# A change to a kernel

A Trainium2 kernel in raw Bass. Each change is traced through the code before it is run; then its result is given, and at the end why.

## The inputs

From the reference program:

~~~python
kernel_name = 'mk_seq_postln_d1_jaxref_r8_093476'
_drawn_inputs = setup_inputs
def setup_inputs(seed: int=0):
    np.random.seed(seed)
    _w = jnp.asarray
    def _L0_attn_setup():
        import jax, jax.numpy as jnp
        import numpy as np
        HIDDEN = 256
        HEADS = 16
        HEAD_DIM = HIDDEN // HEADS
        NEG = -10000000000.0
        key = jax.random.key(seed)
        k1, k2, k3 = jax.random.split(key, 3)
        x = jax.random.normal(k1, (2, 256, HIDDEN), dtype=jnp.float32)
        w_qkv = jax.random.normal(k2, (HIDDEN, 3 * HIDDEN), dtype=jnp.float32) / np.sqrt(HIDDEN)
        w_out = jax.random.normal(k3, (HIDDEN, HIDDEN), dtype=jnp.float32) / np.sqrt(HIDDEN)
        return {'x': x, 'w_qkv': w_qkv, 'w_out': w_out}
    _L0_attn_in = _L0_attn_setup()
    def _L0_ffn_setup():
        import jax, jax.numpy as jnp
        import numpy as np
        NUM_EXPERTS = 32
        TOP_K = 4
        HIDDEN = 256
        INTER = 96
        key = jax.random.key(seed)
        k1, k2, k3, k4 = jax.random.split(key, 4)
        hidden_states = jax.random.normal(k1, (4, 64, HIDDEN), dtype=jnp.float32)
        gate = jax.random.normal(k2, (HIDDEN, NUM_EXPERTS), dtype=jnp.float32) * 0.02
        gate_up_proj = jax.random.normal(k3, (NUM_EXPERTS, HIDDEN, 2 * INTER), dtype=jnp.float32) * 0.02
        down_proj = jax.random.normal(k4, (NUM_EXPERTS, INTER, HIDDEN), dtype=jnp.float32) * 0.02
        return {'hidden_states': hidden_states, 'gate': gate, 'gate_up_proj': gate_up_proj, 'down_proj': down_proj}
    _L0_ffn_in = _L0_ffn_setup()
    _d = {'L0_attn_x': _L0_attn_in['x'], 'L0_attn_w_qkv': _L0_attn_in['w_qkv'], 'L0_attn_w_out': _L0_attn_in['w_out'], 'L0_ffn_gate': _L0_ffn_in['gate'], 'L0_ffn_gate_up_proj': _L0_ffn_in['gate_up_proj'], 'L0_ffn_down_proj': _L0_ffn_in['down_proj']}
    _x0 = _d['L0_attn_x']
    _d['L0_attn_x'] = jax.random.normal(jax.random.fold_in(jax.random.key(seed), 1), (4, 512, 256), dtype=_x0.dtype)
    del _x0
    return _d
def setup_inputs(seed=0):
    import zlib
    import numpy as np
    out = dict(_drawn_inputs(seed))
    spreads = {}
    factors = {'L0_ffn_gate': 8.0, 'L0_ffn_gate_up_proj': 8.0, 'L0_ffn_down_proj': 8.0}
    for name, (base, spread) in spreads.items():
        noise = np.random.default_rng([zlib.crc32(name.encode()), seed]).standard_normal(out[name].shape)
        drawn = base * np.exp(spread * noise) if base else spread * noise
        out[name] = jnp.asarray(drawn.astype(out[name].dtype))
    for name, factor in factors.items():
        out[name] = (out[name] * factor).astype(out[name].dtype)
    return out
~~~

## The kernel

This version passes the check below. Parts that the changes do not touch are left out, as marked.

~~~python
from contextlib import ExitStack
import concourse.bass as bass
from concourse import mybir
ALU = mybir.AluOpType
ACT = mybir.ActivationFunctionType
AX = mybir.AxisListType
F32 = mybir.dt.float32
BF16 = mybir.dt.bfloat16
I32 = mybir.dt.int32
B, S, D = 4, 512, 256
H, HD = 16, 16
NE, FF = 32, 96
NT = B * S // 128
EPS = 1e-5
RG = 3
LAG = 4
NPT = 4
TOPK = 4
TILES = B * S * TOPK // 128 + NE - 1
CAP = B * S + 128
ROW = D + 4
NXG = 14
WROW = 4 * FF + D
PE_MASKED = 28
WEIGHTS = ((0, 3, 75), (3, 3, 80), (6, 3, 120), (9, 3, 125), (12, 3, 130), (15, 4, 142), (19, 3, 145), (22, 3, 160),
           (25, 3, 163), (28, 4, 165))
NY = 6
PADDING = 1 << 20
LN_EXP_SET = 6
PAIRS = 8 * B
SPLITS = ((0, 3, 0), (48, 2, 1), (80, 1, 2))
QUADS = PAIRS // 2
PV_TILES = [(0,), (1,), (3, 2)]
ACT_FILLS = range(20, 32)
TOGETHER = 8
CONSTS = ("ones", "idf1", "idf", "mneg0", "mneg", "idb", "low", "ui1", "ui", "iot", "jcol", "ds", "onef",
          "pad0", "pad", "xp0", "v1")
READY = {name: n + 1 for n, name in enumerate(CONSTS)}
MISC = ("xt", "qk", "v", "xg", "wot", "wog", "sendmax", "norm", "att", "proj", "place", "count", "ends", "table")
def make_plan():
    plan = [("inputs",), ("x", 1)]
    rows, placed = [], set()
    agenda = []
    def put(slot, *units):
        agenda.extend((slot, u) for u in units)
        agenda.sort(key=lambda entry: entry[0])
    def follow(slot, u):
# ... lines 48 to 67 left out
        elif u[0] == "route":
            assert all(r[1] >= u[1] or r[3] for r in rows), "weights of rows that are still to come"
    def run_slot(slot, most):
        due = [entry for entry in agenda if entry[0] <= slot]
        for entry in due:
            if entry[1][0] in MISC:
                if not most:
                    continue
                most -= 1
            agenda.remove(entry)
            follow(slot, entry[1])
# ... lines 79 to 104 left out
    for lo, n, slot in WEIGHTS:
# ... lines 106 to 135 left out
    plan += [("rows", B - 1, q, k) for q in range(2) for k in range(TOPK)]
    plan += [("fill", 0)]
    plan += [("count",), ("ends",), ("table",)]
    plan += [("rows", B - 1, q, k) for q in range(2, 4) for k in range(TOPK)]
    plan += [("fill", n) for n in range(ACT_FILLS[0], NE, 4)]
    return plan
class Steps:
    def __init__(self):
        self.n = 0
    def one(self):
        self.n += 1
        return 1
def build(nc, x, w_qkv, w_out, gate, gup, dwn, out):
    ctx = ExitStack()
    with ctx:
        def sb(name, shape, dt):
            return ctx.enter_context(nc.sbuf_tensor(name, shape, dt))
        def sem(name):
            return ctx.enter_context(nc.semaphore(name))
        base = (nc.sbuf_base + 63) // 64 * 64
        region = 159 * 1024
        sb("region", [128, (region + 64) // 4], F32)
        place = [base]
        def at(name, shape, dt):
            n = 2 if dt == BF16 else 4
            for d in shape[1:]:
                n *= d
            t = nc.alloc_sbuf_tensor_at(name, shape, dt, offset=place[0])
            place[0] += (n + 63) // 64 * 64
            assert place[0] <= base + region, (name, place[0] - base)
            return t
        X = sb("X", [128, NT, D], F32)
        GT = sb("GT", [128, 2, NE], F32)
        MX = sb("MX", [128, 4, 4, 4], F32)
        NM = sb("NM", [16, 2, 2, 128], BF16)
        ST = sb("ST", [128, NT, 6], F32)
        MV = sb("MV", [128, NT, 2], F32)
        RS = sb("RS", [128, NT], F32)
        RZ = sb("RZ", [128, NT], F32)
        VE = sb("VE", [128, NT], F32)
        idf = sb("idf", [128, 128], F32)
        idb = sb("idb", [128, 128], BF16)
        mneg = sb("mneg", [128, 2, 128], BF16)
        XL = sb("XL", [128, B, 4, NE], F32)
        CS = sb("CS", [128, NE], F32)
        WOT = sb("WOT", [128, 2, D], F32)
        XP = sb("XP", [128, 4, TOPK, ROW], F32)
        LG = sb("LG", [128, 4, NE], F32)
        T8 = sb("T8", [128, 4, 8], F32)
        IX = sb("IX", [128, 4, 8], mybir.dt.uint32)
        IE = sb("IE", [128, 16], F32)
        OH = sb("OH", [128, 16, NE], F32)
        MB = sb("MB", [128, NT, NE], BF16)
        POS = sb("POS", [128, 4, NE], F32)
        BASE = sb("BASE", [128, 2, NE], F32)
        RF = sb("RF", [128, 16], F32)
        RI = sb("RI", [128, 2, 16], I32)
        EW = sb("EW", [128, 4, TOPK], F32)
        SW = sb("SW", [128, 4], F32)
        DS = sb("DS", [128, NT * TOPK], I32)
        iot = sb("iot", [128, NE], F32)
        jcol = sb("jcol", [128, 1], F32)
        ones = sb("ones", [128, 128], BF16)
        low = sb("low", [128, 128], BF16)
        ui = sb("ui", [NE, 2 * NE], BF16)
        onef = sb("onef", [128, 128], F32)
        pad = sb("pad", [128, ROW], F32)
        NC = sb("NC", [NE, 1], F32)
        NI = sb("NI", [NE, 2], I32)
        NB = sb("NB", [NE, 128], BF16)
        EN = sb("EN", [128, 2 * NE], F32)
        JK = sb("JK", [128, 2, NE], F32)
        TF = sb("TF", [128, 6], F32)
        TI = sb("TI", [2, 128], I32)
        FI = sb("FI", [1, NE], I32)
        DM = sb("DM", [1, 1], F32)
        W = at("W", [128, NE * WROW], F32)
        w_end = place[0]
        place[0] = base + 6 * WROW * 4
        XT = at("XT", [128, 2, 2, S], F32)
        WQ = at("WQ", [128, 2, 3 * D], F32)
        PA = at("PA", [128, 2, 3, 512], BF16)
        RE = at("RE", [128, 2, 512], F32)
        QS, KS, V = [None] * RG, [None] * RG, [None] * 2
# ... lines 220 to 223 left out
        place[0] = max(place[0], w_end)
# ... lines 225 to 227 left out
        pt_at = place[0]
        PT = at("PT", [128, NPT, 5, 512], F32)
        AT = at("AT", [128, 2, 512], F32)
        AN = at("AN", [128, 4, D], F32)
        WO = at("WO", [128, 2, D + NE], F32)
        RAW = at("RAW", [128, 2, 512], F32)
        SM = at("SM", [128, 2, 16], F32)
        place[0] = pt_at
        XG = at("XG", [128, NXG, ROW], F32)
        XGT = at("XGT", [128, 2, 2, 128], F32)
        SG = at("SG", [128, 2, FF], F32)
        HH = at("HH", [128, 2, FF], F32)
        HT = at("HT", [FF, 2, 128], F32)
        Y = at("Y", [128, NY, D], F32)
        place[0] = base
        YL = at("YL", [128, NT // 2, 2, TOPK, D], F32)
        PS = ctx.enter_context(nc.psum_tensor("PS", [128, 8, 512], F32))
        SC = nc.dram_tensor("scratch_qk", [2, B, 2, 3, HD, 8, S], BF16)
        XS = nc.dram_tensor("scratch_slots", [NE * CAP + 128, ROW], F32)
        YK = nc.dram_tensor("scratch_y", [B * S * TOPK, D], F32)
# ... lines 248 to 250 left out
        ykr = YK[:, :].rearrange("(t p k) d -> p t k d", p=128, k=TOPK)
        plan = make_plan()
        rank = {}
        kinds = {}
# ... lines 255 to 269 left out
        consts = sem("consts")
        x_in = [sem(f"x_in{b}") for b in range(B)]
        wq_in, one_in, wo_in, gt_in, spare_in = (sem(n) for n in ("wq_in", "one_in", "wo_in", "gt_in", "spare_in"))
        w_in = sem("w_in")
# ... lines 274 to 283 left out
        top_diff, top_exp, top_mask = sem("top_diff"), sem("top_exp"), sem("top_mask")
        row_of, fill_at = sem("row_of"), sem("fill_at")
        xp_row, xp_weight, xp_index = sem("xp_row"), sem("xp_weight"), sem("xp_index")
        xs_out = [sem(f"xs_out{q}") for q in range(4)]
        fill_out = [sem(f"fill_out{n}") for n in range(NE)]
        tile_at = sem("tile_at")
        dve_step, act_step, pool_step = sem("dve_step"), sem("act_step"), sem("pool_step")
# ... lines 291 to 295 left out
        yk_out = [sem(f"yk_out{r}") for r in range(NY)]
# ... lines 297 to 299 left out
        def full(u):
            k, n = bank[u]
            return misc_full[k], n + 1
        def free(u):
            k, n = bank[u]
            return misc_free[k], n + 1
        def wait_misc(e, u):
            k, n = bank[u]
            if n:
                e.wait_ge(misc_free[k], n)
        def wait_const(e, *names):
            e.wait_ge(consts, max(READY[n] for n in names))
        def wait_st_group(e, g):
            if g >= 0:
                e.wait_ge(st_full, 20 * (g + 1))
        def wait_pv(e, p):
            if p >= 0:
                e.wait_ge(pv_full, p // 2 + 1)
        def wait_rows(e, b, q):
            if b:
                e.wait_ge(xs_out[q], 64 * b)
        def wait_all_rows(e):
            for q in range(4):
                e.wait_ge(xs_out[q], 64 * B)
        def pair_scores(u, h0, whole, both, two):
            if u < 2:
                return [(h0 + u, whole, 0)]
            if u < 4:
                return [(h0 + u - 2, both, 0), (h0 + u - 2, 3 - whole, 384)]
            return [(h0, two, 0), (h0 + 1, two, 256)]
        def row_values(engine, row):
            return nc.values_load_multi_w_load_instructions(
                row, engines=[engine], min_val=0, max_val=NE * CAP,
                skip_runtime_bounds_check_because="counts of rows and experts bound what the tables hold")[1]
        block = ctx.enter_context(nc.Block())
        @block.sync
        def _(e):
            slot = {}
            def load_tile(j):
                if j < NE:
                    e.wait_ge(fill_out[j], 16)
                if j >= NXG:
                    e.wait_ge(yk_out[(j - NXG) % NY], 16 * ((j - NXG) // NY + 1))
                if j % TOGETHER == 0:
                    slot.update(zip(range(j, j + TOGETHER),
                                    row_values(mybir.EngineType.SP, TI[0:1, j:min(j + TOGETHER, TILES)])))
                e.dma_start(XG[:, j % NXG, :], XS[bass.ds(slot[j], 128), :]).then_inc(xg_in[j % NXG], 16)
            for u in plan:
                kind, a = u[0], u[1:]
# ... lines 349 to 413 left out
                elif kind == "fill" and a[0] == 0:
                    e.wait_ge(fill_at, 1)
                    for n in range(0, ACT_FILLS[0], 4):
                        for q, v in enumerate(row_values(mybir.EngineType.SP, FI[0:1, n:n + 4])):
                            e.dma_start(XS[bass.ds(v, 128), :], pad[:, :]).then_inc(fill_out[n + q], 16)
            e.wait_ge(tile_at, 3)
            e.wait_ge(spare_in, 16)
            wait_all_rows(e)
            wait_pv(e, PAIRS - 1)
            for j in range(TILES):
# ... lines 424 to 434 left out
        def _(e):
            for u in plan:
# ... lines 437 to 600 left out
                elif kind == "ends":
                    wait_misc(e, u)
                    wait_const(e, "ui")
                    e.wait_ge(tile_at, 1)
                    e.matmul(PS[:, k, 0:2 * NE], NB[:, :], ui[:, :], start=True, stop=True).then_inc(done, 1)
                elif kind == "table":
# ... lines 607 to 610 left out
            def stage_a(j):
                if j >= 2:
                    e.wait_ge(xgt_out, j - 1)
                e.wait_ge(xg_in[j % NXG], 16 * (j // NXG + 1))
                for c in range(2):
                    t = e.transpose(PS[:, j % 2, 128 * c:128 * c + 128],
                                    XG[:, j % NXG, 128 * c:128 * c + 128], idf[:, :])
                t.then_inc(xgt_full, 1)
            def load_experts(j):
                reg.update(zip(range(j, j + TOGETHER),
                               nc.values_load_multi_w_load_instructions(
                                   TI[1:2, j:min(j + TOGETHER, TILES)], engines=[mybir.EngineType.PE], min_val=0,
                                   max_val=(NE - 1) * WROW,
                                   skip_runtime_bounds_check_because="an expert's number is kept below their count")[1]))
            def stage_b(j):
                if j >= 2:
                    e.wait_ge(hh_out, j - 1)
                e.wait_ge(xgt_out, j + 1)
                for c in range(2):
                    t = e.matmul(PS[:, 2 + j % 2, 0:2 * FF], XGT[:, j % 2, c, :],
                                 W[:, bass.ds(reg[j] + 2 * FF * c, 2 * FF)], start=(c == 0), stop=(c == 1))
                t.then_inc(gu_full, 1)
                if (j + 1) % TOGETHER == 0:
                    load_experts(j + 1)
            def stage_c(j):
                if j >= 2:
                    e.wait_ge(ht_out, j - 1)
                e.wait_ge(hh_out, j + 1)
                e.transpose(PS[0:FF, 4 + j % 2, 0:128], HH[:, j % 2, :], idf[:, :]).then_inc(ht_full, 1)
            def stage_d(j):
                if j >= 2:
                    e.wait_ge(y_out, j - 1)
                e.wait_ge(ht_out, j + 1)
                e.matmul(PS[:, 6 + j % 2, 0:D], HT[:, j % 2, :], W[0:FF, bass.ds(reg[j] + 4 * FF, D)],
                         start=True, stop=True).then_inc(y_full, 1)
            e.wait_ge(tile_at, 3)
            e.wait_ge(max_free, 5 * PAIRS)
            e.wait_ge(st_exp, 5 * PAIRS)
            e.wait_ge(raw_out, QUADS)
            load_experts(0)
            for i in range(TILES + 3):
                if i < TILES:
                    stage_a(i)
                if i == 1:
                    e.wait_ge(w_in, 48 * kinds["w"])
                if 0 <= i - 1 < TILES:
                    stage_b(i - 1)
                if 0 <= i - 2 < TILES:
                    stage_c(i - 2)
                if 0 <= i - 3:
                    stage_d(i - 3)
            e.wait_ge(hh_out, TILES)
            for n in range(NT // 2):
                k = n % 4
# ... lines 665 to 673 left out
        def _(e):
            step = Steps()
            def table_set():
                e.add_instruction(mybir.InstLoadActFuncSet(
                    name=nc.get_next_instruction_name(), engine=mybir.EngineType.Activation,
                    act_func_set_id=LN_EXP_SET, ins=[], outs=[]))
            def inverse_deviation(n, t, tiles):
                y = RS[:, t:t + tiles]
                e.wait_ge(ln_var, n)
                e.activation(y, VE[:, t:t + tiles], ACT.Ln).then_inc(act_step, step.one())
                e.wait_ge(act_step, step.n)
                e.activation(y, y, ACT.Exp, scale=-0.5).then_inc(ln_rs, 1)
            def scale_rows(n, t, tiles):
                e.wait_ge(ln_bias, n)
                for q in range(tiles):
                    e.activation(X[:, t + q, :], X[:, t + q, :], ACT.Identity, bias=RZ[:, t + q:t + q + 1],
                                 scale=RS[:, t + q:t + q + 1]).then_inc(ln_out, 1)
            table_set()
            for u in plan:
# ... lines 693 to 766 left out
                elif kind == "fill" and a[0] in ACT_FILLS:
                    n, = a
                    e.wait_ge(fill_at, 1)
                    wait_const(e, "pad")
                    for q, v in enumerate(row_values(mybir.EngineType.Activation, FI[0:1, n:n + 4])):
                        e.dma_start(XS[bass.ds(v, 128), :], pad[:, :]).then_inc(fill_out[n + q], 16)
            e.activation(DM[:, :], idf[0:1, 0:1], ACT.Silu)
            def stage_b(j):
                e.wait_ge(gu_full, j + 1)
                if j >= 2:
                    e.wait_ge(hh_out, j - 1)
                e.activation(SG[:, j % 2, :], PS[:, 2 + j % 2, 0:FF], ACT.Silu).then_inc(sg_out, 1)
            def stage_c(j):
                e.wait_ge(ht_full, j + 1)
                if j >= 2:
                    e.wait_ge(y_full, j - 1)
                e.activation(HT[:, j % 2, :], PS[0:FF, 4 + j % 2, 0:128], ACT.Copy).then_inc(ht_out, 1)
            def stage_d(j):
                e.wait_ge(y_full, j + 1)
                if j >= NY:
                    e.wait_ge(yk_out[j % NY], 16 * (j // NY))
                e.activation(Y[:, j % NY, :], PS[:, 6 + j % 2, 0:D], ACT.Copy).then_inc(y_out, 1)
            for i in range(TILES + 3):
                if 0 <= i - 1 < TILES:
                    stage_b(i - 1)
                if 0 <= i - 2 < TILES:
                    stage_c(i - 2)
                if 0 <= i - 3:
                    stage_d(i - 3)
# ... lines 796 to 802 left out
        def _(e):
            step = Steps()
            def variance(t, signal, value):
                e.wait_ge(signal, value)
                for q in range(2):
                    e.bn_stats(ST[:, t + q, :], X[:, t + q, :]).then_inc(dve_step, step.one())
                e.wait_ge(dve_step, step.n)
                for q in range(2):
                    e.bn_aggr(MV[:, t + q, :], ST[:, t + q, :]).then_inc(dve_step, step.one())
                e.wait_ge(dve_step, step.n)
                e.tensor_scalar(VE[:, t:t + 2], MV[:, t:t + 2, 1], EPS, None, ALU.add).then_inc(ln_var, 1)
# ... lines 814 to 830 left out
            for u in plan:
# ... lines 832 to 852 left out
                elif kind == "max":
# ... lines 854 to 856 left out
                    M = MX[:, s % 4, :, :]
# ... lines 858 to 982 left out
                elif kind == "count":
# ... lines 984 to 989 left out
                    e.tensor_copy(NC[:, 0:1], NI[:, 1:2]).then_inc(dve_step, step.one())
                    e.wait_ge(dve_step, step.n)
                    wait_const(e, "ui")
                    e.tensor_scalar(NB[:, :], ones[0:NE, :], NC[:, 0:1], None, ALU.mult).then_inc(tile_at, 1)
                elif kind == "ends":
                    e.wait_ge(*full(u))
                    e.tensor_copy(EN[:, :], PS[:, k, 0:2 * NE]).then_inc(done, 1)
                    e.wait_ge(*free(u))
                    wait_const(e, "onef")
                    e.scalar_tensor_tensor(out=JK[:, 0, :], in0=EN[:, 0:NE], scalar=jcol[:, 0:1], in1=onef[:, 0:NE],
                                           op0=ALU.is_le, op1=ALU.mult,
                                           accum_out=TF[:, 0:1]).then_inc(dve_step, step.one())
                    e.scalar_tensor_tensor(out=JK[:, 1, :], in0=EN[:, 0:NE], scalar=jcol[:, 0:1],
                                           in1=EN[:, NE:2 * NE], op0=ALU.is_le, op1=ALU.mult,
                                           accum_out=TF[:, 1:2]).then_inc(dve_step, step.one())
                    e.wait_ge(dve_step, step.n)
                    e.tensor_tensor(TF[:, 2:3], jcol[:, :], TF[:, 1:2], ALU.subtract).then_inc(dve_step, step.one())
                    e.tensor_scalar(TF[:, 3:4], TF[:, 0:1], float(NE), 128.0, ALU.is_lt,
                                    ALU.mult).then_inc(dve_step, step.one())
                    e.wait_ge(dve_step, step.n)
                    e.tensor_tensor(TF[:, 2:3], TF[:, 2:3], TF[:, 3:4], ALU.mult).then_inc(dve_step, step.one())
                    e.wait_ge(dve_step, step.n)
                    e.scalar_tensor_tensor(out=TF[:, 4:5], in0=TF[:, 0:1], scalar=float(CAP), in1=TF[:, 2:3],
                                           op0=ALU.mult, op1=ALU.add).then_inc(dve_step, step.one())
                    e.tensor_scalar(TF[:, 5:6], TF[:, 0:1], float(NE - 1), float(WROW), ALU.min,
                                    ALU.mult).then_inc(tile_at, 1)
                elif kind == "table":
                    e.wait_ge(*full(u))
                    e.tensor_copy(TI[:, :], PS[0:2, k, 0:128]).then_inc(tile_at, 1)
            def stage_a(j):
                e.wait_ge(xgt_full, j + 1)
                if j >= 2:
                    e.wait_ge(gu_full, j - 1)
                e.tensor_copy(XGT[:, j % 2, :, :].rearrange("p c n -> p (c n)"),
                              PS[:, j % 2, 0:256]).then_inc(xgt_out, 1)
            def stage_b(j):
                e.wait_ge(sg_out, j + 1)
                if j >= 2:
                    e.wait_ge(ht_full, j - 1)
                e.scalar_tensor_tensor(out=HH[:, j % 2, :], in0=PS[:, 2 + j % 2, FF:2 * FF],
                                       scalar=XG[:, j % NXG, D:D + 1], in1=SG[:, j % 2, :], op0=ALU.mult,
                                       op1=ALU.mult).then_inc(hh_out, 1)
            for i in range(TILES + 1):
                if i < TILES:
                    stage_a(i)
                if i:
                    stage_b(i - 1)
# ... lines 1037 to 1046 left out
        def _(e):
            def wait_const_before(name):
                e.wait_ge(consts, READY[name])
# ... lines 1050 to 1063 left out
            e.affine_select(out=ui[:, NE:2 * NE], in_=ones[0:NE, 0:NE], compare_op=ALU.is_equal, fill=0.0, base=0,
                            pattern=[[1, NE]], channel_multiplier=-1).then_inc(consts, 1)
            e.iota(iot[:, :], pattern=[[1, NE]], base=0, channel_multiplier=0,
                   allow_small_or_imprecise_dtypes=True).then_inc(consts, 1)
            e.iota(jcol[:, :], pattern=[[0, 1]], base=0, channel_multiplier=1,
                   allow_small_or_imprecise_dtypes=True).then_inc(consts, 1)
# ... lines 1070 to 1074 left out
            e.memset(pad[:, D + 1:D + 2].bitcast(I32), PADDING).then_inc(consts, 1)
            e.memset(XP[:, :, :, D + 2:ROW], 0.0).then_inc(consts, 1)
            e.memset(V[0][:, :, :, HD:2 * HD], 1.0)
            e.memset(V[1][:, :, :, HD:2 * HD], 1.0).then_inc(consts, 1)
# ... lines 1079 to 1107 left out
            for j in range(TILES):
                e.wait_ge(y_out, j + 1)
                e.indirect_dma_start(
                    out=YK[:, :], out_offset=bass.IndirectOffsetOnAxis(
                        ap=XG[:, j % NXG, D + 1:D + 2].bitcast(I32), axis=0),
                    in_=Y[:, j % NY, :], in_offset=None, bounds_check=B * S * TOPK - 1,
                    oob_is_err=False).then_inc(yk_out[j % NY], 16)
# ... lines 1115 to 1118 left out
_INS = ['L0_attn_x', 'L0_attn_w_qkv', 'L0_attn_w_out', 'L0_ffn_gate', 'L0_ffn_gate_up_proj', 'L0_ffn_down_proj']
def kernel(**inputs):
# ... lines 1121 to 1126 left out
    for name in _INS:
        a = _np.ascontiguousarray(inputs[name])
        arrays[f"in_{name}_dram"] = a
        args.append(nc.dram_tensor(f"in_{name}_dram", a.shape, _mybir.dt.from_np(a.dtype), kind="ExternalInput").ap())
    args.append(nc.dram_tensor("out_0_dram", (B, S, D), F32, kind="ExternalOutput").ap())
# ... lines 1132 to 1135 left out
~~~

## The check

Each version is built for the chip and then run in the instruction-level simulator with its race detector on. The run must end, and the outputs must be finite and agree with the reference within bounds. A version can fail by a data race, a semaphore race, a deadlock, NaN or inf, wrong values, a read of memory that it has not written, or a refusal by the build. The simulator fills memory that was never written with NaN and refuses most reads of bytes that still belong to an earlier tile. The race detector takes semaphore waits and drains, with what follows from them, as order. Queue order serves between TensorE's matmuls and transposes, except in the row-tile case below; on another engine it does not order a compute instruction's write after an earlier compute instruction's read, whatever the distance. It also counts as data races, when nothing orders them, two engines on one PSUM bank and 32-partition quadrant, reads included; two matmuls from different row tiles of one tiling mode into one bank and quadrant; and two Pool instructions in which different Q7 cores both read or both write the same 16 partitions, the cores being counted from each operand's start partition. A wait on an engine's compute instruction covers its earlier compute instructions. Most reads of SBUF or PSUM bytes last written under another tensor's name are refused, padding included.

## Change 1, to the kernel above

~~~diff
--- before.py
+++ after.py
@@ -19,24 +19,24 @@
 TILES = B * S * TOPK // 128 + NE - 1
 CAP = B * S + 128
 ROW = D + 4
-NXG = 14
+NXG = 24
 WROW = 4 * FF + D
 PE_MASKED = 28
 WEIGHTS = ((0, 3, 75), (3, 3, 80), (6, 3, 120), (9, 3, 125), (12, 3, 130), (15, 4, 142), (19, 3, 145), (22, 3, 160),
            (25, 3, 163), (28, 4, 165))
-NY = 6
-PADDING = 1 << 20
+NY = 24
 LN_EXP_SET = 6
 PAIRS = 8 * B
 SPLITS = ((0, 3, 0), (48, 2, 1), (80, 1, 2))
 QUADS = PAIRS // 2
 PV_TILES = [(0,), (1,), (3, 2)]
-ACT_FILLS = range(20, 32)
+EARLY = -(-((B - 1) * S * TOPK - 127 * NE) // 128)
 TOGETHER = 8
-CONSTS = ("ones", "idf1", "idf", "mneg0", "mneg", "idb", "low", "ui1", "ui", "iot", "jcol", "ds", "onef",
+CONSTS = ("ones", "idf1", "idf", "mneg0", "mneg", "idb", "low", "ui1", "ui2", "ui", "iot", "jcol", "ds", "onef",
           "pad0", "pad", "xp0", "v1")
 READY = {name: n + 1 for n, name in enumerate(CONSTS)}
-MISC = ("xt", "qk", "v", "xg", "wot", "wog", "sendmax", "norm", "att", "proj", "place", "count", "ends", "table")
+MISC = ("xt", "qk", "v", "xg", "wot", "wog", "sendmax", "norm", "att", "proj", "place", "count", "ends", "table",
+        "ecount", "eends", "etable")
 def make_plan():
     plan = [("inputs",), ("x", 1)]
     rows, placed = [], set()
@@ -65,6 +65,10 @@
             put(slot + (6 if u[1] == B - 2 else 5), ("place", u[1]))
         elif u[0] == "place":
             placed.add(u[1])
+            if u[1] == B - 2:
+                put(slot + 1, ("ecount",))
+                put(slot + 3, ("eends",))
+                put(slot + 5, ("etable",))
         elif u[0] == "route":
             assert all(r[1] >= u[1] or r[3] for r in rows), "weights of rows that are still to come"
     def run_slot(slot, most):
@@ -133,11 +137,11 @@
             plan.append(rows.pop(0))
         run_slot(agenda[0][0], 1)
     plan += rows
+    plan += [("early",)]
     plan += [("rows", B - 1, q, k) for q in range(2) for k in range(TOPK)]
-    plan += [("fill", 0)]
+    plan += [("fill",)]
     plan += [("count",), ("ends",), ("table",)]
     plan += [("rows", B - 1, q, k) for q in range(2, 4) for k in range(TOPK)]
-    plan += [("fill", n) for n in range(ACT_FILLS[0], NE, 4)]
     return plan
 class Steps:
     def __init__(self):
@@ -197,16 +201,21 @@
         jcol = sb("jcol", [128, 1], F32)
         ones = sb("ones", [128, 128], BF16)
         low = sb("low", [128, 128], BF16)
-        ui = sb("ui", [NE, 2 * NE], BF16)
+        ui = sb("ui", [NE, 3 * NE], BF16)
         onef = sb("onef", [128, 128], F32)
         pad = sb("pad", [128, ROW], F32)
         NC = sb("NC", [NE, 1], F32)
         NI = sb("NI", [NE, 2], I32)
         NB = sb("NB", [NE, 128], BF16)
-        EN = sb("EN", [128, 2 * NE], F32)
-        JK = sb("JK", [128, 2, NE], F32)
-        TF = sb("TF", [128, 6], F32)
-        TI = sb("TI", [2, 128], I32)
+        EC = sb("EC", [NE, 1], F32)
+        EB = sb("EB", [NE, 128], BF16)
+        EU = sb("EU", [NE, 3], F32)
+        UB = sb("UB", [NE, 128], BF16)
+        EN = POS[:, :, :].rearrange("p q n -> p (q n)")
+        TF = sb("TF", [128, 8], F32)
+        ETF = sb("ETF", [128, 6], F32)
+        TI = sb("TI", [2, TILES - EARLY], I32)
+        ETI = sb("ETI", [2, EARLY], I32)
         FI = sb("FI", [1, NE], I32)
         DM = sb("DM", [1, 1], F32)
         W = at("W", [128, NE * WROW], F32)
@@ -225,30 +234,31 @@
         QS[1] = at("QS1", [128, 8, S], BF16)
         KS[1] = at("KS1", [128, 8, S], BF16)
         V[1] = at("V1", [128, 4, H, 2 * HD], F32)
-        pt_at = place[0]
         PT = at("PT", [128, NPT, 5, 512], F32)
+        at_at = place[0]
         AT = at("AT", [128, 2, 512], F32)
         AN = at("AN", [128, 4, D], F32)
         WO = at("WO", [128, 2, D + NE], F32)
         RAW = at("RAW", [128, 2, 512], F32)
         SM = at("SM", [128, 2, 16], F32)
-        place[0] = pt_at
+        place[0] = w_end
         XG = at("XG", [128, NXG, ROW], F32)
         XGT = at("XGT", [128, 2, 2, 128], F32)
         SG = at("SG", [128, 2, FF], F32)
         HH = at("HH", [128, 2, FF], F32)
         HT = at("HT", [FF, 2, 128], F32)
         Y = at("Y", [128, NY, D], F32)
+        assert place[0] <= at_at, "the buffers of the experts end before those of the last chain"
         place[0] = base
         YL = at("YL", [128, NT // 2, 2, TOPK, D], F32)
         PS = ctx.enter_context(nc.psum_tensor("PS", [128, 8, 512], F32))
         SC = nc.dram_tensor("scratch_qk", [2, B, 2, 3, HD, 8, S], BF16)
         XS = nc.dram_tensor("scratch_slots", [NE * CAP + 128, ROW], F32)
-        YK = nc.dram_tensor("scratch_y", [B * S * TOPK, D], F32)
+        YK = nc.dram_tensor("scratch_y", [B * S * TOPK + 128, D], F32)
         xr = x.rearrange("b (t p) d -> p (b t) d", p=128)
         outr = out.rearrange("b (t p) d -> p (b t) d", p=128)
         w3 = W[:, :].rearrange("p (x n) -> p x n", x=NE)
-        ykr = YK[:, :].rearrange("(t p k) d -> p t k d", p=128, k=TOPK)
+        ykr = YK[0:B * S * TOPK, :].rearrange("(t p k) d -> p t k d", p=128, k=TOPK)
         plan = make_plan()
         rank = {}
         kinds = {}
@@ -285,8 +295,8 @@
         row_of, fill_at = sem("row_of"), sem("fill_at")
         xp_row, xp_weight, xp_index = sem("xp_row"), sem("xp_weight"), sem("xp_index")
         xs_out = [sem(f"xs_out{q}") for q in range(4)]
-        fill_out = [sem(f"fill_out{n}") for n in range(NE)]
-        tile_at = sem("tile_at")
+        fill_out = sem("fill_out")
+        tile_at, early_at = sem("tile_at"), sem("early_at")
         dve_step, act_step, pool_step = sem("dve_step"), sem("act_step"), sem("pool_step")
         xg_in = [sem(f"xg_in{r}") for r in range(NXG)]
         xgt_full, xgt_out = sem("xgt_full"), sem("xgt_out")
@@ -327,22 +337,24 @@
             if u < 4:
                 return [(h0 + u - 2, both, 0), (h0 + u - 2, 3 - whole, 384)]
             return [(h0, two, 0), (h0 + 1, two, 256)]
-        def row_values(engine, row):
+        row_starts = {lo: range(lo, min(lo + TOGETHER, end)) for first, end in ((0, EARLY), (EARLY, TILES))
+                      for lo in range(first, end, TOGETHER)}
+        def table_piece(row, tiles):
+            table, first = (ETI, 0) if tiles[0] < EARLY else (TI, EARLY)
+            return table[row:row + 1, tiles[0] - first:tiles[-1] + 1 - first]
+        def row_values(engine, row, most=NE * CAP):
             return nc.values_load_multi_w_load_instructions(
-                row, engines=[engine], min_val=0, max_val=NE * CAP,
+                row, engines=[engine], min_val=0, max_val=most,
                 skip_runtime_bounds_check_because="counts of rows and experts bound what the tables hold")[1]
         block = ctx.enter_context(nc.Block())
         @block.sync
         def _(e):
             slot = {}
             def load_tile(j):
-                if j < NE:
-                    e.wait_ge(fill_out[j], 16)
                 if j >= NXG:
                     e.wait_ge(yk_out[(j - NXG) % NY], 16 * ((j - NXG) // NY + 1))
-                if j % TOGETHER == 0:
-                    slot.update(zip(range(j, j + TOGETHER),
-                                    row_values(mybir.EngineType.SP, TI[0:1, j:min(j + TOGETHER, TILES)])))
+                if j in row_starts:
+                    slot.update(zip(row_starts[j], row_values(mybir.EngineType.SP, table_piece(0, row_starts[j]))))
                 e.dma_start(XG[:, j % NXG, :], XS[bass.ds(slot[j], 128), :]).then_inc(xg_in[j % NXG], 16)
             for u in plan:
                 kind, a = u[0], u[1:]
@@ -411,16 +423,24 @@
                     for n in range(2):
                         e.dma_start(QS[g % RG][96 + n:97 + n, h0:h0 + 4, :].rearrange("p h (q c) -> p (h q) c", c=128),
                                     NM[:, s % 2, n, :]).then_inc(nm_in[s % 2], 16)
-                elif kind == "fill" and a[0] == 0:
+                elif kind == "early":
+                    e.wait_ge(early_at, 3)
+                    for q in range(4):
+                        wait_rows(e, B - 1, q)
+                    wait_pv(e, PAIRS - 1)
+                    for j in range(EARLY):
+                        load_tile(j)
+                elif kind == "fill":
                     e.wait_ge(fill_at, 1)
-                    for n in range(0, ACT_FILLS[0], 4):
-                        for q, v in enumerate(row_values(mybir.EngineType.SP, FI[0:1, n:n + 4])):
-                            e.dma_start(XS[bass.ds(v, 128), :], pad[:, :]).then_inc(fill_out[n + q], 16)
+                    wait_const(e, "pad")
+                    for n in range(0, NE, 4):
+                        for v in row_values(mybir.EngineType.SP, FI[0:1, n:n + 4]):
+                            e.dma_start(XS[bass.ds(v, 128), :], pad[:, :]).then_inc(fill_out, 16)
             e.wait_ge(tile_at, 3)
             e.wait_ge(spare_in, 16)
+            e.wait_ge(fill_out, 16 * NE)
             wait_all_rows(e)
-            wait_pv(e, PAIRS - 1)
-            for j in range(TILES):
+            for j in range(EARLY, TILES):
                 load_tile(j)
             for r in range(NY):
                 e.wait_ge(yk_out[r], 16 * len(range(r, TILES, NY)))
@@ -602,7 +622,27 @@
                     wait_misc(e, u)
                     wait_const(e, "ui")
                     e.wait_ge(tile_at, 1)
-                    e.matmul(PS[:, k, 0:2 * NE], NB[:, :], ui[:, :], start=True, stop=True).then_inc(done, 1)
+                    e.matmul(PS[:, k, 0:3 * NE], NB[:, :], ui[:, :], start=True, stop=True)
+                    e.matmul(PS[:, k, 3 * NE:4 * NE], UB[:, :], ui[:, NE:2 * NE], start=True,
+                             stop=True).then_inc(done, 1)
+                elif kind == "ecount":
+                    wait_misc(e, u)
+                    e.wait_ge(top_mask, B - 1)
+                    for tt in range(NT - 4):
+                        t = e.matmul(PS[0:NE, k, 0:1], MB[:, tt, :], ones[:, 0:1], start=(tt == 0),
+                                     stop=(tt == NT - 5))
+                    t.then_inc(done, 1)
+                elif kind == "eends":
+                    wait_misc(e, u)
+                    wait_const(e, "ui")
+                    e.wait_ge(early_at, 1)
+                    e.matmul(PS[:, k, 0:2 * NE], EB[:, :], ui[:, 0:2 * NE], start=True, stop=True)
+                    e.matmul(PS[0:NE, k, 2 * NE:2 * NE + 1], ui[:, 0:NE], EB[:, 0:1], start=True,
+                             stop=True).then_inc(done, 1)
+                elif kind == "etable":
+                    wait_misc(e, u)
+                    e.wait_ge(early_at, 2)
+                    e.transpose(PS[0:2, k, 0:128], ETF[:, 4:6], idf[:, :]).then_inc(done, 1)
                 elif kind == "table":
                     wait_misc(e, u)
                     e.wait_ge(tile_at, 2)
@@ -617,11 +657,8 @@
                                     XG[:, j % NXG, 128 * c:128 * c + 128], idf[:, :])
                 t.then_inc(xgt_full, 1)
             def load_experts(j):
-                reg.update(zip(range(j, j + TOGETHER),
-                               nc.values_load_multi_w_load_instructions(
-                                   TI[1:2, j:min(j + TOGETHER, TILES)], engines=[mybir.EngineType.PE], min_val=0,
-                                   max_val=(NE - 1) * WROW,
-                                   skip_runtime_bounds_check_because="an expert's number is kept below their count")[1]))
+                reg.update(zip(row_starts[j], row_values(mybir.EngineType.PE, table_piece(1, row_starts[j]),
+                                                         (NE - 1) * WROW)))
             def stage_b(j):
                 if j >= 2:
                     e.wait_ge(hh_out, j - 1)
@@ -630,7 +667,7 @@
                     t = e.matmul(PS[:, 2 + j % 2, 0:2 * FF], XGT[:, j % 2, c, :],
                                  W[:, bass.ds(reg[j] + 2 * FF * c, 2 * FF)], start=(c == 0), stop=(c == 1))
                 t.then_inc(gu_full, 1)
-                if (j + 1) % TOGETHER == 0:
+                if j + 1 in row_starts and j + 1 != EARLY:
                     load_experts(j + 1)
             def stage_c(j):
                 if j >= 2:
@@ -643,22 +680,26 @@
                 e.wait_ge(ht_out, j + 1)
                 e.matmul(PS[:, 6 + j % 2, 0:D], HT[:, j % 2, :], W[0:FF, bass.ds(reg[j] + 4 * FF, D)],
                          start=True, stop=True).then_inc(y_full, 1)
-            e.wait_ge(tile_at, 3)
+            def experts(lo, hi):
+                for i in range(lo, hi + 3):
+                    if i < hi:
+                        stage_a(i)
+                    if lo <= i - 1 < hi:
+                        stage_b(i - 1)
+                    if lo <= i - 2 < hi:
+                        stage_c(i - 2)
+                    if lo <= i - 3:
+                        stage_d(i - 3)
+            e.wait_ge(early_at, 3)
             e.wait_ge(max_free, 5 * PAIRS)
             e.wait_ge(st_exp, 5 * PAIRS)
             e.wait_ge(raw_out, QUADS)
+            e.wait_ge(w_in, 48 * kinds["w"])
             load_experts(0)
-            for i in range(TILES + 3):
-                if i < TILES:
-                    stage_a(i)
-                if i == 1:
-                    e.wait_ge(w_in, 48 * kinds["w"])
-                if 0 <= i - 1 < TILES:
-                    stage_b(i - 1)
-                if 0 <= i - 2 < TILES:
-                    stage_c(i - 2)
-                if 0 <= i - 3:
-                    stage_d(i - 3)
+            experts(0, EARLY)
+            e.wait_ge(tile_at, 3)
+            load_experts(EARLY)
+            experts(EARLY, TILES)
             e.wait_ge(hh_out, TILES)
             for n in range(NT // 2):
                 k = n % 4
@@ -764,12 +805,6 @@
                     wait_rows(e, b, q)
                     e.activation(XP[:, q, :, 0:D], X[:, tt, :].unsqueeze(1).broadcast_to([128, TOPK, D]),
                                  ACT.Copy).then_inc(xp_row, 1)
-                elif kind == "fill" and a[0] in ACT_FILLS:
-                    n, = a
-                    e.wait_ge(fill_at, 1)
-                    wait_const(e, "pad")
-                    for q, v in enumerate(row_values(mybir.EngineType.Activation, FI[0:1, n:n + 4])):
-                        e.dma_start(XS[bass.ds(v, 128), :], pad[:, :]).then_inc(fill_out[n + q], 16)
             e.activation(DM[:, :], idf[0:1, 0:1], ACT.Silu)
             def stage_b(j):
                 e.wait_ge(gu_full, j + 1)
@@ -786,13 +821,16 @@
                 if j >= NY:
                     e.wait_ge(yk_out[j % NY], 16 * (j // NY))
                 e.activation(Y[:, j % NY, :], PS[:, 6 + j % 2, 0:D], ACT.Copy).then_inc(y_out, 1)
-            for i in range(TILES + 3):
-                if 0 <= i - 1 < TILES:
-                    stage_b(i - 1)
-                if 0 <= i - 2 < TILES:
-                    stage_c(i - 2)
-                if 0 <= i - 3:
-                    stage_d(i - 3)
+            def experts(lo, hi):
+                for i in range(lo, hi + 3):
+                    if lo <= i - 1 < hi:
+                        stage_b(i - 1)
+                    if lo <= i - 2 < hi:
+                        stage_c(i - 2)
+                    if lo <= i - 3:
+                        stage_d(i - 3)
+            experts(0, EARLY)
+            experts(EARLY, TILES)
             table_set()
             for t in range(0, NT + 2, 2):
                 if t < NT:
@@ -987,35 +1025,78 @@
                     e.tensor_scalar(NI[:, 1:2], NI[:, 0:1], 7, None,
                                     ALU.logical_shift_right).then_inc(dve_step, step.one())
                     e.wait_ge(dve_step, step.n)
-                    e.tensor_copy(NC[:, 0:1], NI[:, 1:2]).then_inc(dve_step, step.one())
+                    e.tensor_tensor(NC[:, 0:1], NI[:, 1:2], EU[:, 2:3], ALU.subtract).then_inc(dve_step, step.one())
                     e.wait_ge(dve_step, step.n)
                     wait_const(e, "ui")
                     e.tensor_scalar(NB[:, :], ones[0:NE, :], NC[:, 0:1], None, ALU.mult).then_inc(tile_at, 1)
                 elif kind == "ends":
                     e.wait_ge(*full(u))
-                    e.tensor_copy(EN[:, :], PS[:, k, 0:2 * NE]).then_inc(done, 1)
+                    e.tensor_copy(EN[:, :], PS[:, k, 0:4 * NE]).then_inc(done, 1)
                     e.wait_ge(*free(u))
                     wait_const(e, "onef")
-                    e.scalar_tensor_tensor(out=JK[:, 0, :], in0=EN[:, 0:NE], scalar=jcol[:, 0:1], in1=onef[:, 0:NE],
-                                           op0=ALU.is_le, op1=ALU.mult,
-                                           accum_out=TF[:, 0:1]).then_inc(dve_step, step.one())
-                    e.scalar_tensor_tensor(out=JK[:, 1, :], in0=EN[:, 0:NE], scalar=jcol[:, 0:1],
-                                           in1=EN[:, NE:2 * NE], op0=ALU.is_le, op1=ALU.mult,
-                                           accum_out=TF[:, 1:2]).then_inc(dve_step, step.one())
-                    e.wait_ge(dve_step, step.n)
-                    e.tensor_tensor(TF[:, 2:3], jcol[:, :], TF[:, 1:2], ALU.subtract).then_inc(dve_step, step.one())
-                    e.tensor_scalar(TF[:, 3:4], TF[:, 0:1], float(NE), 128.0, ALU.is_lt,
+                    tiles, early = EN[:, NE:2 * NE], EN[:, 3 * NE:4 * NE]
+                    for n, (ends, sum_of) in enumerate(((0, onef[:, 0:NE]), (0, tiles), (0, early), (2, early))):
+                        e.scalar_tensor_tensor(out=OH[:, n, :], in0=EN[:, NE * ends:NE * ends + NE],
+                                               scalar=jcol[:, 0:1], in1=sum_of, op0=ALU.is_le, op1=ALU.mult,
+                                               accum_out=TF[:, n:n + 1]).then_inc(dve_step, step.one())
+                    e.wait_ge(dve_step, step.n)
+                    e.scalar_tensor_tensor(out=TF[:, 6:7], in0=jcol[:, :], scalar=TF[:, 1:2], in1=TF[:, 2:3],
+                                           op0=ALU.subtract, op1=ALU.subtract).then_inc(dve_step, step.one())
+                    e.tensor_scalar(TF[:, 7:8], TF[:, 0:1], float(NE), 128.0, ALU.is_lt,
                                     ALU.mult).then_inc(dve_step, step.one())
                     e.wait_ge(dve_step, step.n)
-                    e.tensor_tensor(TF[:, 2:3], TF[:, 2:3], TF[:, 3:4], ALU.mult).then_inc(dve_step, step.one())
-                    e.wait_ge(dve_step, step.n)
-                    e.scalar_tensor_tensor(out=TF[:, 4:5], in0=TF[:, 0:1], scalar=float(CAP), in1=TF[:, 2:3],
+                    e.scalar_tensor_tensor(out=TF[:, 6:7], in0=TF[:, 6:7], scalar=TF[:, 3:4], in1=TF[:, 7:8],
+                                           op0=ALU.add, op1=ALU.mult).then_inc(dve_step, step.one())
+                    e.wait_ge(dve_step, step.n)
+                    e.scalar_tensor_tensor(out=TF[:, 4:5], in0=TF[:, 0:1], scalar=float(CAP), in1=TF[:, 6:7],
                                            op0=ALU.mult, op1=ALU.add).then_inc(dve_step, step.one())
                     e.tensor_scalar(TF[:, 5:6], TF[:, 0:1], float(NE - 1), float(WROW), ALU.min,
                                     ALU.mult).then_inc(tile_at, 1)
+                elif kind == "ecount":
+                    e.wait_ge(*full(u))
+                    e.tensor_copy(NI[:, 0:1], PS[0:NE, k, 0:1]).then_inc(done, 1)
+                    e.wait_ge(*free(u))
+                    e.tensor_scalar(NI[:, 1:2], NI[:, 0:1], 7, None,
+                                    ALU.logical_shift_right).then_inc(dve_step, step.one())
+                    e.wait_ge(dve_step, step.n)
+                    e.tensor_copy(EC[:, 0:1], NI[:, 1:2]).then_inc(dve_step, step.one())
+                    e.wait_ge(dve_step, step.n)
+                    wait_const(e, "ui")
+                    e.tensor_scalar(EB[:, :], ones[0:NE, :], EC[:, 0:1], None, ALU.mult).then_inc(early_at, 1)
+                elif kind == "eends":
+                    e.wait_ge(*full(u))
+                    e.tensor_scalar(EU[:, 0:1], PS[0:NE, k, 2 * NE:2 * NE + 1], float(EARLY), None,
+                                    ALU.min).then_inc(dve_step, step.one())
+                    e.tensor_scalar(EU[:, 1:2], PS[0:NE, k, 2 * NE:2 * NE + 1], EC[:, 0:1], float(EARLY),
+                                    ALU.subtract, ALU.min).then_inc(dve_step, step.one())
+                    e.tensor_copy(EN[:, 0:2 * NE], PS[:, k, 0:2 * NE]).then_inc(done, 1)
+                    e.wait_ge(dve_step, step.n)
+                    e.tensor_tensor(EU[:, 2:3], EU[:, 0:1], EU[:, 1:2], ALU.subtract).then_inc(dve_step, step.one())
+                    e.wait_ge(dve_step, step.n)
+                    e.tensor_scalar(UB[:, :], ones[0:NE, :], EU[:, 2:3], None,
+                                    ALU.mult).then_inc(dve_step, step.one())
+                    e.wait_ge(*free(u))
+                    wait_const(e, "onef")
+                    for n, sum_of in enumerate((onef[:, 0:NE], EN[:, NE:2 * NE])):
+                        e.scalar_tensor_tensor(out=OH[:, n, :], in0=EN[:, 0:NE], scalar=jcol[:, 0:1], in1=sum_of,
+                                               op0=ALU.is_le, op1=ALU.mult,
+                                               accum_out=ETF[:, n:n + 1]).then_inc(dve_step, step.one())
+                    e.wait_ge(dve_step, step.n)
+                    e.scalar_tensor_tensor(out=ETF[:, 2:3], in0=jcol[:, :], scalar=ETF[:, 1:2], in1=onef[:, 0:1],
+                                           op0=ALU.subtract, op1=ALU.mult).then_inc(dve_step, step.one())
+                    e.tensor_scalar(ETF[:, 3:4], ETF[:, 0:1], float(CAP), None,
+                                    ALU.mult).then_inc(dve_step, step.one())
+                    e.wait_ge(dve_step, step.n)
+                    e.scalar_tensor_tensor(out=ETF[:, 4:5], in0=ETF[:, 2:3], scalar=128.0, in1=ETF[:, 3:4],
+                                           op0=ALU.mult, op1=ALU.add).then_inc(dve_step, step.one())
+                    e.tensor_scalar(ETF[:, 5:6], ETF[:, 0:1], float(NE - 1), float(WROW), ALU.min,
+                                    ALU.mult).then_inc(early_at, 1)
+                elif kind == "etable":
+                    e.wait_ge(*full(u))
+                    e.tensor_copy(ETI[:, :], PS[0:2, k, 0:EARLY]).then_inc(early_at, 1)
                 elif kind == "table":
                     e.wait_ge(*full(u))
-                    e.tensor_copy(TI[:, :], PS[0:2, k, 0:128]).then_inc(tile_at, 1)
+                    e.tensor_copy(TI[:, :], PS[0:2, k, 0:TILES - EARLY]).then_inc(tile_at, 1)
             def stage_a(j):
                 e.wait_ge(xgt_full, j + 1)
                 if j >= 2:
@@ -1029,11 +1110,14 @@
                 e.scalar_tensor_tensor(out=HH[:, j % 2, :], in0=PS[:, 2 + j % 2, FF:2 * FF],
                                        scalar=XG[:, j % NXG, D:D + 1], in1=SG[:, j % 2, :], op0=ALU.mult,
                                        op1=ALU.mult).then_inc(hh_out, 1)
-            for i in range(TILES + 1):
-                if i < TILES:
-                    stage_a(i)
-                if i:
-                    stage_b(i - 1)
+            def experts(lo, hi):
+                for i in range(lo, hi + 1):
+                    if i < hi:
+                        stage_a(i)
+                    if i > lo:
+                        stage_b(i - 1)
+            experts(0, EARLY)
+            experts(EARLY, TILES)
             for t in range(0, NT + 2, 2):
                 if t < NT:
                     e.wait_ge(early_sum, t // 2 + 1)
@@ -1063,6 +1147,8 @@
                             pattern=[[1, NE]], channel_multiplier=-1).then_inc(consts, 1)
             e.affine_select(out=ui[:, NE:2 * NE], in_=ones[0:NE, 0:NE], compare_op=ALU.is_equal, fill=0.0, base=0,
                             pattern=[[1, NE]], channel_multiplier=-1).then_inc(consts, 1)
+            e.affine_select(out=ui[:, 2 * NE:3 * NE], in_=ones[0:NE, 0:NE], compare_op=ALU.is_gt, fill=0.0, base=0,
+                            pattern=[[1, NE]], channel_multiplier=-1).then_inc(consts, 1)
             e.iota(iot[:, :], pattern=[[1, NE]], base=0, channel_multiplier=0,
                    allow_small_or_imprecise_dtypes=True).then_inc(consts, 1)
             e.iota(jcol[:, :], pattern=[[0, 1]], base=0, channel_multiplier=1,
@@ -1072,7 +1158,8 @@
             e.memset(onef[:, :], 1.0).then_inc(consts, 1)
             e.memset(pad[:, :], 0.0).then_inc(consts, 1)
             wait_const_before("pad0")
-            e.memset(pad[:, D + 1:D + 2].bitcast(I32), PADDING).then_inc(consts, 1)
+            e.iota(pad[:, D + 1:D + 2].bitcast(I32), pattern=[[0, 1]], base=B * S * TOPK,
+                   channel_multiplier=1).then_inc(consts, 1)
             e.memset(XP[:, :, :, D + 2:ROW], 0.0).then_inc(consts, 1)
             e.memset(V[0][:, :, :, HD:2 * HD], 1.0)
             e.memset(V[1][:, :, :, HD:2 * HD], 1.0).then_inc(consts, 1)
@@ -1110,8 +1197,7 @@
                 e.indirect_dma_start(
                     out=YK[:, :], out_offset=bass.IndirectOffsetOnAxis(
                         ap=XG[:, j % NXG, D + 1:D + 2].bitcast(I32), axis=0),
-                    in_=Y[:, j % NY, :], in_offset=None, bounds_check=B * S * TOPK - 1,
-                    oob_is_err=False).then_inc(yk_out[j % NY], 16)
+                    in_=Y[:, j % NY, :], in_offset=None).then_inc(yk_out[j % NY], 16)
             for n in range(NT // 2):
                 e.wait_ge(yl_in[n], 32)
                 e.tensor_tensor(YL[:, n, :, 2, :], YL[:, n, :, 2, :], YL[:, n, :, 3, :],
~~~

### Trace

1. Hunks in order.
 - Constants: NXG 14→24, NY 6→24, PADDING and ACT_FILLS removed, EARLY added, `"ui2"` and three MISC kinds added.
 - Plan: `ecount`, `eends` and `etable` follow place of B-2; `early` comes before the last rows; there is one `fill`.
 - SBUF: `ui` is widened, EN becomes a view of POS, JK is gone. EC, EB, EU, UB, ETF and ETI are new, and TI is [2, TILES-EARLY].
 - Overlay: XG to Y start at `w_end`. YK gains 128 rows.
 - Semaphores: one `fill_out`, plus `early_at`.
 - SP: early loads, all fills, late loads.
 - PE, ACT, DVE: expert loops split at EARLY, with new table arithmetic.
 - Pool: a third block of `ui`, an iota in `pad`, and a YK scatter without a bounds check.

2. Sizes. TILES = 64+31 = 95. EARLY = ceil((6144-4064)/128) = ceil(16.25) = 17. After three batches, 6144 rows over 32 experts leave at most 127 each outside full tiles, so at least 17 full tiles exist. `row_starts` has 0, 8, 16 (one tile), then 17, 25, ..., 89. The late table holds 78.

3. Overlay space. XG 24960 + XGT 2048 + SG 768 + HH 768 + HT 1024 + Y 24576 = 54144 bytes from `w_end`. QS1, KS1 and V1 (8192 each) plus PT (40960) give at least 65536 before `at_at`, so the new assert holds. The plain tensors change by -256 -256 -200 +8 +64 +4 +256 +12 +256 +24 +68 = -20 bytes. The visible sum is about 49740 + 162880 = 212620 before and 212600 after, against about 208 KiB. Rounding of tiny tensors could add about 200 bytes, which fits if rounding is to 32. Semaphores change by -31+10+18+1 = -2.

4. Does XG over QS1/KS1/V1/PT race with attention? SP's early unit has `wait_pv(e, PAIRS - 1)`, so every PV matmul, and the PE reads before it, is done. XGT is written by DVE after `xgt_full`, which follows PE's waits on `st_exp`, `max_free` and `raw_out`. SG, HH, HT and Y come further down that chain. This closes.

5. Early table. EC = count>>7, broadcast in EB. The `eends` matmul gives inclusive ends and counts (if the unprinted first `ui` block is >=). ETF[0] is the expert and ETF[1] its first tile; the slot is `CAP*e + 128*(j-start)`. EU[:,0] = min(end,17), EU[:,1] = min(end-EC,17), and their difference is the tiles used. All counts are small and exact in bf16.

6. Late table. The third block of `ui` is strict, so EN columns 64:96 are exclusive starts. TF3 sums early over experts up to e, and TF2 over those below e. `(j-TF1-TF2+TF3)` = early[e] + j - start, correct. With TF0 = 32, TF7 = 0 and the slot is NE*CAP, the spare rows. Correct.

7. DVE reuse of POS and OH. The EN copy follows `full(u)`, which PE raises after `early_at` 1, a later DVE instruction than place of B-2. The last EN reads are waited through `dve_step`. Whether a route unit leaves OH or POS live across `eends` lies in lines left out.

8. PSUM. In `ends`, the second start=True clears bits but not data, per the Trainium skill's PSUM page, so columns 0:96 survive. stage_a(0) and stage_a(1) write banks 0 and 1 without the former `tile_at` 3 wait. Banks 2 and up need `xgt_out`, `hh_out` or `ht_out`, which DVE raises only after its plan. Banks 0 and 1 are safe if misc units use other banks; the bank map is left out.

9. Rings. load_tile(24) waits `yk_out[0]` ≥ 16; load_tile(94) waits `yk_out[22]` ≥ 48, tile 70's third use of that slot. ACT stage_d(24) waits `yk_out[0]` ≥ 16. All match. Early loads 0..16 need no `yk_out`. At the end `16*len(range(r,95,24))` totals 95 DMAs. `fill_out` is waited only at its total, 512.

10. Deadlock? SP's early unit needs PV and batch 2 scatters, none of which need later SP work. PE runs `table` before experts(0,17). DVE and ACT then join, and PE drains to d(16) before `tile_at` 3. Registers load at 0, 8, 16, 17, 25, ... and 95 is not a start. No cycle is visible.

11. XS: do early reads meet batch 3 scatters or fills? Early tiles lie below floor128(count after three batches); later rows and fills lie above. Fills run beside scatters at data-dependent addresses in the passing version too, and are disjoint there.

12. YK: where do padding rows go? Before, index 1<<20 exceeded `bounds_check` and the row was dropped. Now `pad` carries `base=B * S * TOPK, channel_multiplier=1`, so pad partition p names row 8192+p. Rows 8192..8319 exist, so nothing is out of bounds. One tile's padding takes consecutive pad rows, so there is no repeat inside one DMA.

13. Across DMAs? An expert's partial tile with m pad rows writes 8192..8192+m-1; the next expert's partial tile starts at 8192 again. Every unused tail tile loads the spare rows and, if these hold `pad` (the fill is left out), writes all of 8192..8319. Pool's loop has only `e.wait_ge(y_out, j + 1)` between scatters.

14. Is there an indirect order? ACT's Y write for tile j waits `yk_out[j % 24]`, the scatter 24 tiles earlier. Between scatters j and j+1 no wait on `yk_out[j % 24]` exists on Pool, ACT, DVE or PE. Issue order on Pool does not help: the skill's DMA page says that two DMAs through one queue are not ordered and that only the completion semaphore orders them. The late half has at least one partial tile per expert whose count is no multiple of 128, so overlapping unordered writes of one DRAM row occur on every schedule. Values would agree (zero rows give zero), but the accesses race.

15. Could the detector miss it? It may ignore addresses of indirect writes. Passing scatters beside fills on XS show only that it does not take the whole tensor as written. If it uses real rows, row 8192 is hit by two open DMAs.

16. Weighing. The table arithmetic, rings and overlays hold. The foremost fault is the write-after-write on YK rows 8192 and up, present on every schedule; second is banks 0 and 1 against unseen misc readers. The forecast is a data race, with real doubt over how indirect destinations are tracked.

Verdict before the run: it fails with a data race (chance of passing: 46 in 100).

### Result

The version deadlocked.

~~~text
DeadlockException: Deadlock detected!
simulate(): machine quiescent with 6 timeline(s) still parked — deadlock:
  Core 0: ACT waits for PE, PE waits for ACT.
  Core 0: ACT is stuck at I-8174 (EventSemaphore, just before kernel.py:784): misc_full1 (Sem112) is 46 and must be >= 47. PE I-4218 (Matmult, kernel.py:562) would add 1, but comes 4 instructions after I-4214, where PE is stuck; 5 more instructions would add to it.
  Core 0: PE is stuck at I-4214 (EventSemaphore, just before kernel.py:562): misc_free1 (Sem114) is 45 and must be >= 46. ACT I-8175 (Activation, kernel.py:784) would add 1, but comes 1 instruction after I-8174, where ACT is stuck; 5 more instructions would add to it.
  Core 0: DVE is stuck at I-10149 (Reciprocal, kernel.py:922): misc_full0 (Sem111) is 46 and must be >= 47. PE I-4276 (Matmult, kernel.py:553) would add 1, but comes 41 instructions after I-4214, where PE is stuck; 5 more instructions would add to it.
  Core 0: PL is stuck at I-11542 (EventSemaphore, just before kernel.py:1191): xp_row (Sem142) is 11 and must be >= 12. ACT I-8190 (Activation, kernel.py:806) would add 1, but comes 11 instructions after I-8174, where ACT is stuck; 4 more instructions would add to it.
  Core 0: SP is stuck at I-425 (EventSemaphore, just before kernel.py:346): xs_out3 (Sem148) is 128 and must be >= 192. PL I-11545 (DMACopy, kernel.py:1191) would add 16, but comes 2 instructions after I-11542, where PL is stuck; 7 more instructions would add to it.
~~~

## Trying a fix

PE I-4214 needs `misc_free1` 46, but it is 45, while `misc_full1` is 46: one filled unit was never released. ACT I-8175 could add one only after `misc_full1` 47, which PE's blocked Matmult I-4218 gives. The DVE copies of `ecount` and `eends` raise `done`; the new `etable` copy raises only `early_at`. `table` could omit `done` as the last misc unit, but `etable` is followed by others, so it is likely bank 1's forty-sixth unit. The copy must raise `done`, and SP can take that release through `free(("etable",))`. PE can wait for `tile_at` 3, which covers the earlier ETI copy.

~~~diff
--- before.py
+++ after.py
@@ -425,5 +425,5 @@
                                     NM[:, s % 2, n, :]).then_inc(nm_in[s % 2], 16)
                 elif kind == "early":
-                    e.wait_ge(early_at, 3)
+                    e.wait_ge(*free(("etable",)))
                     for q in range(4):
                         wait_rows(e, B - 1, q)
@@ -691,5 +691,5 @@
                     if lo <= i - 3:
                         stage_d(i - 3)
-            e.wait_ge(early_at, 3)
+            e.wait_ge(tile_at, 3)
             e.wait_ge(max_free, 5 * PAIRS)
             e.wait_ge(st_exp, 5 * PAIRS)
@@ -1094,5 +1094,5 @@
                 elif kind == "etable":
                     e.wait_ge(*full(u))
-                    e.tensor_copy(ETI[:, :], PS[0:2, k, 0:EARLY]).then_inc(early_at, 1)
+                    e.tensor_copy(ETI[:, :], PS[0:2, k, 0:EARLY]).then_inc(done, 1)
                 elif kind == "table":
                     e.wait_ge(*full(u))
~~~

With `done` raised, every misc unit that has a successor releases its bank, so PE passes 46 and ACT can follow. The free count of `etable` cannot be reached by a later unit first, because PE waits for it before refilling the bank. `tile_at` 3 depends only on PE's finished plan and on DVE, so it adds no cycle. The shared padding rows of YK may now show as a race between scatters, and reuse of OH or POS remains unseen. Chance of passing: 58 in 100.

The patched version failed with a data race.

~~~text
RaceCondition: Single-core race (core 0)
WRITE(scratch_y) without proper synchronization with prior op WRITE(scratch_y) that updates yk_out18 to 16, but this WRITE only waited on yk_out18 >= 0. Both are SDMA packets (numbered per (queue, engine) ring, over the whole run, in the order their producers registered them): prior is packet #82 on SWDGE queue 0 (qPoolDynamic) engine 3; current is packet #84 on SWDGE queue 0 (qPoolDynamic) engine 0: different SDMA engines of one queue, and nothing but a waited semaphore orders packets across engines. Remedy: wait the earlier DMA's semaphore before issuing the later one, or keep every packet o [cut]
[cut]
~~~

### A second try, on top of the first

The deadlock is gone, and a write-after-write that it hid now shows. Trace steps 12 to 14 found it. The prior `scratch_y` scatter raises `yk_out18` to 16, likely tile 18 in the late half; the current one waited only for 0. Packets #82 and #84 are on engines 3 and 0, which nothing orders. The message is cut after that. Every `pad` row p carries index 8192+p, and removing `bounds_check` made those writes real, so two tiles with padding write the same YK rows. A repair must drop padding or order every scatter. Restoring the bound 8191 drops all padding indices, the lowest being 8192, and keeps the scatters free of each other; the iota in `pad` can stay, and real rows are written once.

~~~diff
--- before.py
+++ after.py
@@ -1198,5 +1198,6 @@
                     out=YK[:, :], out_offset=bass.IndirectOffsetOnAxis(
                         ap=XG[:, j % NXG, D + 1:D + 2].bitcast(I32), axis=0),
-                    in_=Y[:, j % NY, :], in_offset=None).then_inc(yk_out[j % NY], 16)
+                    in_=Y[:, j % NY, :], in_offset=None, bounds_check=B * S * TOPK - 1,
+                    oob_is_err=False).then_inc(yk_out[j % NY], 16)
             for n in range(NT // 2):
                 e.wait_ge(yl_in[n], 32)
~~~

Padding indices 8192 to 8319 all exceed 8191 and are dropped, as the former larger index was, while indices 0 to 8191 each name one row of one tile. The scatter's form is the one in the passing kernel, and its semaphore still receives 16. The run had already got into the late scatters, so the early table and overlays have been exercised. The combine, the final waits and the values remain to be seen. Chance of passing: 82 in 100.

The patched version passed the check.

The runs confirm the missing free and, apart from it, the YK race; the patched version was not run on a chip. Both are cured. "A repair must drop padding or order every scatter" is too strict: separate padding rows per tile would do. The unchecked scatter is given up.

## Why change 1 failed

Two rules decide. By the code's `wait_misc`, every misc unit with a successor on its bank owes one `misc_free`; before the change only `table` left it out, with no misc unit after it. By the Trainium skill's DMA page only a completion semaphore orders two DMAs' writes to one row; the old `bounds_check` made padding write nothing. A chip would hang too, since PE and ACT each wait for a count that only the other can bring about.

The trace in hindsight. Step 10 went wrong: "No cycle is visible". It ordered the large phases but never counted `misc_free` for the three new units. Comparing the signal of each new unit's last reader with `return misc_free[k], n + 1` would have shown the gap. Step 8 looked at the banks for conflicts only and step 5 at the table's arithmetic; neither followed the signal. Step 8 is also wrong that DVE raises `ht_out`: ACT does, in its `stage_c`. Its conclusion about banks 2 and up stands, because ACT waits there for `ht_full`, which PE raises only after DVE's `hh_out`.

Steps 12 to 14 named the second fault, and the second run confirmed it: scatters of different tiles race on the padding rows of YK. That run also settles step 15's doubt, since the detector reported two indirect scatters. The patched version restores `bounds_check=B * S * TOPK - 1` and keeps the iota in `pad`.

The forecast of a data race therefore named a real fault, but not the one met first. Step 16's ranking falls with step 10: a semaphore increment missing within the plan stops the kernel before any scatter into YK. The tile counts of step 2, the byte and semaphore sums of step 3 and the ring counts of step 9 recount correctly.

To carry over. When a unit is added to a counted ring of PSUM banks, check that its last reader increments the bank's free semaphore; a unit copied from the final one of the ring may omit an increment that only the final one can spare. When a bounds check that dropped padding is removed, check that the rows which now receive it are not shared by unordered DMAs.
